# A change to a kernel

A Trainium2 kernel in raw Bass. Each change is traced through the code before it is run; then its result is given, and at the end why.

## The inputs

From the reference program:

~~~python
kernel_name = 'mk_hybrid_d2_jaxref_r8_9a4760'
~~~

The reference program's inputs, by name, type and shape:

~~~text
L0_attn_a_x: float32 [2, 512, 512]
L0_attn_a_Wq_d: float32 [512, 12]
L0_attn_a_bq_d: float32 [12]
L0_attn_a_W_qk: float32 [12, 128]
L0_attn_a_b_qk: float32 [128]
L0_attn_a_Wkv_d: float32 [512, 4]
L0_attn_a_bkv_d: float32 [4]
L0_attn_a_Wv_u: float32 [4, 512]
L0_attn_a_bv_u: float32 [512]
L0_attn_a_Wo: float32 [512, 512]
L0_attn_a_bo: float32 [512]
L0_attn_b_Wq: float32 [4096, 512]
L0_attn_b_Wkr: float32 [512, 512]
L0_attn_b_Wdk: float32 [512, 512]
L0_attn_b_Wupk: float32 [512, 512]
L0_attn_b_Wupv: float32 [1024, 512]
L0_attn_b_Wo: float32 [512, 4096]
L0_ffn_weight: float32 [512, 512]
L0_ffn_bias: float32 [512]
L0_ffn_lora_A: float32 [3, 16, 512]
L0_ffn_lora_B: float32 [3, 512, 16]
L0_ffn_lora_start_indices: int32 [4]
L1_attn_a_wq_a: float32 [192, 512]
L1_attn_a_q_norm_w: float32 [192]
L1_attn_a_wq_b: float32 [6144, 192]
L1_attn_a_wkv_a: float32 [128, 512]
L1_attn_a_kv_norm_w: float32 [64]
L1_attn_a_wkv_b: float32 [8192, 64]
L1_attn_a_wo: float32 [512, 4096]
L1_attn_b_qkv_w: float32 [512, 1536]
L1_attn_b_qkv_b: float32 [1536]
L1_attn_b_out_w: float32 [512, 512]
L1_attn_b_out_b: float32 [512]
L1_ffn_W_base: float32 [512, 512]
L1_ffn_b_base: float32 [512]
L1_ffn_W_router: float32 [8, 512]
L1_ffn_A: float32 [8, 16, 512]
L1_ffn_B: float32 [8, 512, 16]
~~~

## The kernel

This version passes the check below. Parts that the changes do not touch are left out, as marked.

~~~python
from contextlib import ExitStack
import numpy as np
import concourse.bass as bass
from concourse import mybir
F32 = mybir.dt.float32
F32R = mybir.dt.float32r
BF16 = mybir.dt.bfloat16
I32 = mybir.dt.int32
U16 = mybir.dt.uint16
U32 = mybir.dt.uint32
ALU = mybir.AluOpType
ACT = mybir.ActivationFunctionType
AX = mybir.AxisListType
P = 128
BATCH, SEQ, DIM = 2, 512, 512
TILES = BATCH * SEQ // P
QT = SEQ // P
KT = DIM // P
HEADS = 32
LN_EPS = 1e-5
def mm3(pe, out, lhs, rhs, start, stop):
    pe.matmul(out, lhs[0], rhs[0], start=start, stop=False)
    pe.matmul(out, lhs[1], rhs[0], start=False, stop=False)
    return pe.matmul(out, lhs[0], rhs[1], start=False, stop=stop)
def pair(hi, lo, *idx):
    return hi[idx], lo[idx]
class Names:
# ... lines 28 to 30 left out
    def sb(self, name, shape, dt=F32):
        return self.ctx.enter_context(self.nc.sbuf_tensor(f"{self.prefix}_{name}", shape, dt))
    def early(self, name, shape, dt=F32):
        with self.nc.sbuf_tensor(f"{self.prefix}_{name}", shape, dt) as buffer:
            return buffer
    def ps(self, name, shape, dt=F32):
        return self.ctx.enter_context(self.nc.psum_tensor(f"{self.prefix}_{name}", shape, dt))
    def sem(self, name):
        self.sems.append(self.nc.alloc_semaphore(f"{self.prefix}_{name}"))
        return self.sems[-1]
# ... lines 41 to 43 left out
class Norm:
    def __init__(self, n, name, banks, turned=None, xn=None):
# ... lines 46 to 50 left out
        self.turned = [n.ps(f"{name}_turned{i}", [P, KT, P]) for i in range(banks)] if turned is None else turned
        self.s_stats, self.s_aggr, self.s_std, self.s_rstd, self.s_offset = [
            n.sem(f"{name}_{k}") for k in ("stats", "aggr", "std", "rstd", "offset")]
        self.s_xn, self.s_turned, self.s_hi, self.s_lo = [
            n.sem(f"{name}_{k}") for k in ("xn", "turned", "hi", "lo")]
# ... lines 56 to 62 left out
    def factors(self, dve, t):
        dve.wait_ge(self.s_std, t + 1)
        dve.reciprocal(self.rstd[:, t:t + 1], self.std[:, t:t + 1]).then_inc(self.s_rstd, 1)
        dve.wait_ge(self.s_rstd, t + 1)
        dve.scalar_tensor_tensor(self.offset[:, t:t + 1], self.meanvar[:, t, 0:1], -1.0, self.rstd[:, t:t + 1],
                                 ALU.mult, ALU.mult).then_inc(self.s_offset, 1)
# ... lines 69 to 74 left out
    def turn(self, pe, m, t):
        banks = len(self.turned)
        pe.wait_ge(self.s_xn, t + 1)
        if t >= banks:
            pe.wait_ge(self.s_lo, t - banks + 1)
# ... lines 80 to 82 left out
    def hi(self, act, t, into):
        act.wait_ge(self.s_turned, t + 1)
        act.activation(into, self.turned[t % len(self.turned)][:, :, :], ACT.Copy).then_inc(self.s_hi, 1)
    def lo(self, dve, t, into, hi):
        dve.wait_ge(self.s_hi, t + 1)
        dve.tensor_tensor(into, self.turned[t % len(self.turned)][:, :, :], hi.bitcast(F32),
                          ALU.subtract).then_inc(self.s_lo, 1)
def ffn0_chain(nc, m, d, prefix, project=None):
    ADAPTERS, RANK = 3, 16
    filled = list(m.pre_count)
    AR = ADAPTERS * RANK
    with ExitStack() as ctx:
        n = Names(nc, ctx, prefix)
        bias, ones = n.sb("bias", [1, DIM]), n.sb("ones", [2, P])
# ... lines 97 to 115 stand in the diff
            w_of = lambda pre: pre[:, :].rearrange("p (k o) -> p k o", k=KT)
            w_hi = [w_of(m.pre_r[0]), n.sb("w_hi1", [P, KT, DIM], F32R)]
# ... lines 118 to 121 left out
        first, second = Norm(n, "first", banks), Norm(n, "second", banks)
        y = [n.ps(f"y{i}", [P, DIM]) for i in range(2)]
        s_load, s_ones, s_bias, s_blo, s_parts, s_y, s_x = [
# ... lines 125 to 127 left out
        def delta_bank(c):
            return (delta, y[0], y[1])[c][:, :] if c < 3 else delta[:, :]
        @block.sync
        def _(sp):
            sp.dma_start(bias[:, :], d["ffn0_bias"].unsqueeze(0)).then_inc(s_load, 16)
            if project:
# ... lines 134 to 142 stand in the diff
                sp.wait_ge(s_y, QT)
                m.prefetch(sp, 0, m.pre[0][:, 0:KT * 320].rearrange("p (k o) -> p k o", k=KT),
                           d["b1_down"].rearrange("(k p) o -> p k o", p=P))
        @block.gpsimd
        def _(pool):
            pool.memset(ones[:, :], 1.0).then_inc(s_ones, 1)
# ... lines 149 to 159 left out
        def tile_of(turned, t):
            return turned[:, t % 2, :, :]
# ... lines 162 to 164 left out
        def _(act):
            def bias_hi():
                act.wait_ge(s_ones, 1)
# ... lines 168 to 180 stand in the diff
                b, k = divmod(c, KT)
                act.wait_ge(s_merged, c + 1)
                act.activation(w_hi[b][:, k, :], merged[:, c % 2, :], ACT.Copy).then_inc(s_whi, 1)
            def first_hi(t):
                if t >= 2:
# ... lines 186 to 196 stand in the diff
                bias_hi()
                for i in range(TILES + 3):
                    if i >= 3:
                        second.hi(act, i - 3, final(m.xnT_hi, i - 3))
# ... lines 201 to 232 left out
        @block.vector
        def _(dve):
# ... lines 235 to 246 stand in the diff
                if c >= 2:
                    dve.wait_ge(s_wlo, c - 1)
                dve.tensor_tensor(merged[:, c % 2, :], fw[:, c % KT, :], delta_bank(c), ALU.add).then_inc(s_merged, 1)
            def merged_lo(c):
                b, k = divmod(c, KT)
                dve.wait_ge(s_whi, c + 1)
                dve.tensor_tensor(w_lo[b][:, k, :], merged[:, c % 2, :], w_hi[b][:, k, :].bitcast(F32),
                                  ALU.subtract).then_inc(s_wlo, 1)
            def add_first(t):
                dve.wait_ge(s_py, t + 1)
                dve.tensor_tensor(m.x[:, t, :], m.x[:, t, :], p_y[t % 2][:, :], ALU.add).then_inc(s_px, 1)
                dve.wait_ge(s_px, t + 1)
                first.statistics(dve, m, t)
            def add(t):
                dve.wait_ge(s_y, t + 1)
                dve.tensor_tensor(m.x[:, t, :], m.x[:, t, :], y[t % 2][:, :], ALU.add).then_inc(s_x, 1)
                dve.wait_ge(s_x, t + 1)
# ... lines 264 to 273 stand in the diff
                    if 2 <= i <= KT + 1:
                        merged_lo(KT + i - 2)
                    if i >= 3:
                        second.lo(dve, i - 3, final(m.xnT_lo, i - 3), final(m.xnT_hi, i - 3))
                    if 1 <= i <= TILES:
                        first.lo(dve, i - 1, tile_of(xT_lo, i - 1), tile_of(xT_hi, i - 1))
# ... lines 280 to 296 left out
            else:
# ... lines 298 to 303 left out
                for i in range(-1, TILES + 2):
# ... lines 305 to 310 left out
                    if i >= 2:
                        second.lo(dve, i - 2, final(m.xnT_lo, i - 2), final(m.xnT_hi, i - 2))
# ... lines 313 to 316 left out
        @block.tensor
        def _(pe):
# ... lines 319 to 345 stand in the diff
                if c >= 3:
                    pe.wait_ge(s_merged, 1 if c == 3 else c)
                pe.matmul(delta_bank(c), gated_a[:, b, bass.ts(k, P)], lora_b[:, :], start=True, stop=True).then_inc(
                    s_delta, 1)
            def linear(t):
# ... lines 351 to 361 left out
                pe.wait_ge(first.s_hi, t + 1)
# ... lines 363 to 366 left out
                pe.wait_ge(first.s_lo, t + 1)
                for k in range(KT):
                    pe.matmul(y[t % 2][:, :], xT_lo[:, t % 2, k, :], w_hi[b][:, k, :], start=False, stop=False)
                if t == 0:
                    pe.wait_ge(s_ones, 2)
# ... lines 372 to 402 left out
def ffn1_chain(nc, m, d, prefix, project=False):
# ... lines 404 to 406 left out
    HALF = TILES // 2
    AHEAD = 1 if project else 2
    filled = list(m.pre_count)
    with ExitStack() as ctx:
# ... lines 411 to 428 left out
        if project:
            pw = by_k(m.pre[0][:, :])
            pw_hi, pw_lo = n.sb("pw_hi", [P, KT, DIM], F32R), n.sb("pw_lo", [P, KT, DIM], F32R)
            tokT_hi, tokT_lo = n.sb("tokT_hi", [P, 2, KT, P], F32R), n.sb("tokT_lo", [P, 2, KT, P], F32R)
            p_turned, p_y = n.ps("p_turned", [P, KT, P]), n.ps("p_y", [P, DIM])
            s_pwhi, s_pwlo, s_pturned, s_phi, s_plo, s_py, s_px, s_w, s_stored = [
                n.sem(k) for k in ("p_whi", "p_wlo", "p_turned", "p_hi", "p_lo", "p_y", "p_x", "w", "stored")]
        first = Norm(n, "first", 1)
# ... lines 437 to 439 left out
        turned = n.ps("turned", [P, HALF, P])
        y = [n.ps(f"y{i}", [P, DIM]) for i in range(3)]
        s_whi, s_wlo, s_wahi, s_walo, s_wbhi, s_wblo = [n.sem(k) for k in ("whi", "wlo", "wahi", "walo", "wbhi", "wblo")]
# ... lines 443 to 472 left out
        def _(act):
            def first_weights_hi(k):
                act.activation(pw_hi[:, k, :], pw[:, k, :], ACT.Copy).then_inc(s_pwhi, 1)
# ... lines 476 to 538 left out
        def _(dve):
            def first_weights_lo(k):
                dve.wait_ge(s_pwhi, k + 1)
                dve.tensor_tensor(pw_lo[:, k, :], pw[:, k, :], pw_hi[:, k, :].bitcast(F32), ALU.subtract).then_inc(s_pwlo, 1)
# ... lines 543 to 626 left out
            def add(t):
# ... lines 628 to 813 left out
class Units:
# ... lines 815 to 821 left out
        self.turned = [n.ps(f"probsT_ps{i}", [P, QT, P]) for i in range(2)]
# ... lines 823 to 825 left out
            self.recip = n.sb("recip", [P, BATCH, QT, together])
# ... lines 827 to 835 left out
        self.s_scores, self.s_max, self.s_exp, self.s_recip, self.s_turned = [
            n.sem(k) for k in ("scores", "max", "exp", "recip", "turned")]
        self.s_scaled = [n.sem("scaled_even"), n.sem("scaled_odd")]
        self.s_copied = [n.sem("copied_even"), n.sem("copied_odd")]
        self.s_pv, self.s_fill, self.s_hi, self.s_lo = [n.sem(k) for k in ("pv", "fill", "outhi", "outlo")]
# ... lines 841 to 864 left out
    def turn(self, pe, m, i, u, qt):
# ... lines 866 to 907 left out
    def scale(self, eng, i, u, qt):
        eng.wait_ge(self.s_recip, done(i * self.per_turn + u))
        p = self.probs[:, u % 4, 0:self.keys(qt) * P]
        recip = self.recip[:, u % 4:u % 4 + 1]
# ... lines 912 to 923 left out
    def wait_slot(self, eng, i, u, fill):
        turn, h = divmod(u // self.per_batch - 2, self.batches)
        eng.wait_ge(self.s_fill, done(i * self.fills + fill["O", h] + turn * self.fills))
    def lo(self, dve, i, fill, into_lo, into_hi, full):
# ... lines 928 to 948 left out
    def hi(self, act, i, fill, into_hi, full):
        act.wait_ge(self.s_fill, done(i * self.fills + fill))
        act.activation(into_hi, full, ACT.Copy).then_inc(self.s_hi, 1)
class TwoPassUnits(Units):
    def __init__(self, n, fills, together, vdim, probsT_odd):
        self.fills, self.together, self.vdim, self.causal = fills, together, vdim, False
        self.by_query = [n.ps(f"by_query{i}", [P, SEQ]) for i in range(2)]
        self.by_key = [n.ps(f"by_key{i}", [P, SEQ]) for i in range(2)]
# ... lines 957 to 959 left out
        self.recip = n.sb("recip", [P, BATCH, QT, together])
# ... lines 961 to 963 left out
        self.s_scores, self.s_max, self.s_maxT, self.s_shifted, self.s_by_key, self.s_exp = [
            n.sem(k) for k in ("scores", "max", "maxT", "shifted", "by_key", "exp")]
        self.s_fill, self.s_lo, self.s_recip = [n.sem(k) for k in ("fill", "outlo", "recip")]
# ... lines 967 to 997 left out
    def shift(self, dve, i, b, queries):
        dve.wait_ge(self.s_maxT, done(i * BATCH + b))
        dve.tensor_tensor(self.shifted[:, b, :, :].rearrange("p t q -> p (t q)"),
                          self.maxT[:, :, :].rearrange("p t q -> p (t q)"), queries.bitcast(F32),
                          ALU.add).then_inc(self.s_shifted, 1)
    def exponential(self, act, i, b, u, fill):
        act.wait_ge(self.s_by_key, done(self.of(i, b, u)))
        act.wait_ge(self.s_fill, done(i * self.fills + fill - self.fills))
        act.activation(self.probsT[b][:, u // self.together, u % self.together, :, :].rearrange("p t q -> p (t q)"),
# ... lines 1007 to 1013 stand in the diff
    STEPS = TURNS * BATCH
    N = BATCH * SEQ
    NG, NU = 8, QT * G
# ... lines 1017 to 1019 left out
    for step in range(STEPS + 1):
# ... lines 1021 to 1028 left out
    with ExitStack() as ctx:
        n = Names(nc, ctx, prefix)
        down = m.pre[1][:, 0:KT * 2 * P].rearrange("p (k o) -> p k o", k=KT)
        down_hi = m.pre_r[1][:, KT * 2 * P:2 * KT * 2 * P].rearrange("p (k o) -> p k o", k=KT)
        down_lo = n.sb("down_lo", [P, KT, 2 * P], F32R)
# ... lines 1034 to 1041 stand in the diff
        lat_hi, lat_lo = n.sb("lat_hi", [P, N], F32R), n.sb("lat_lo", [P, N], F32R)
        key_part = n.sb("key_part", [P, N], F32R)
        keys = n.sb("keys", [P, N], F32R)
# ... lines 1045 to 1051 stand in the diff
        probsT = [n.sb("probsT", [P, QT, G, QT, P]), m.probsT_odd]
        zeros, s_zeros = n.sb("zeros", [P, P], BF16), n.sem("zeros")
        by_query = [n.ps(f"by_query{i}", [P, 2, SEQ]) for i in range(2)]
        by_key = [n.ps(f"by_key{i}", [P, SEQ]) for i in range(2)]
        aux, out = n.ps("aux", [P, QT, P]), n.ps("out", [P, QT, P])
# ... lines 1057 to 1063 left out
        s_x = [n.sem(f"x{t}") for t in range(TILES)]
        s_starts, s_gate, s_ident, s_const, s_eps = [n.sem(k) for k in ("starts", "gate", "ident", "const", "eps")]
# ... lines 1066 to 1076 stand in the diff
            def load_x(t):
                b, at = divmod(t, QT)
# ... lines 1079 to 1082 left out
            sp.dma_start(m.ident[:, :], d["ident"]).then_inc(s_ident, 16)
            load_x(1)
# ... lines 1085 to 1117 stand in the diff
        def _(act):
            act.wait_ge(s_eps, 1)
            for t in range(TILES + 1):
# ... lines 1121 to 1123 left out
                if t >= 1:
                    norm.hi(act, t - 1, m.xnT_hi[:, :, bass.ts(t - 1, P)])
                if t == 3:
                    act.wait_ge(s_load, 16 * LOADS)
# ... lines 1128 to 1135 stand in the diff
                               bias=down_bias[:, g % 2:g % 2 + 1]).then_inc(s_latev, 1)
            def split_latents(b):
                act.wait_ge(s_latev, 2 * (b + 1))
# ... lines 1139 to 1148 stand in the diff
                    act.wait_ge(s_q, step - 1)
                act.activation(query_part[:, step % 2, :], aux_flat, ACT.Copy, scale=row_kind[:, 2:3])\
                    .then_inc(s_qpart, 1)
            def exponential(step, u):
                kt, j = divmod(u, G)
# ... lines 1154 to 1158 left out
            def output(step):
# ... lines 1160 to 1162 left out
                act.activation(o_sb[:, step % 2, :, :], out[:, :, :], ACT.Copy).then_inc(s_osb, 1)
# ... lines 1164 to 1167 left out
            signed_queries(0)
            latents(3)
# ... lines 1170 to 1177 stand in the diff
                    if g >= 1 and 1 <= step <= STEPS:
                        exponential(step - 1, 2 * g - 2)
# ... lines 1180 to 1185 left out
        def _(dve):
# ... lines 1187 to 1202 left out
            def low_weights(at, lo, full, hi):
                dve.wait_ge(s_hi, at)
                dve.tensor_tensor(lo, full, hi.bitcast(F32), ALU.subtract).then_inc(s_lo, 1)
# ... lines 1206 to 1209 left out
            for t in range(TILES + 1):
# ... lines 1211 to 1214 left out
                if t >= 1:
                    norm.lo(dve, t - 1, m.xnT_lo[:, :, bass.ts(t - 1, P)], m.xnT_hi[:, :, bass.ts(t - 1, P)])
                if t == 4:
# ... lines 1218 to 1233 stand in the diff
            low_latents(0)
            mix_keys(0)
            def mix_queries(step):
                dve.wait_ge(s_qpart, step + 1)
                dve.scalar_tensor_tensor(queries[:, step % 2, :], aux_flat, row_kind[:, 3:4],
                                         query_part[:, step % 2, :].bitcast(F32), ALU.mult,
                                         ALU.add).then_inc(s_q, 1)
            def maximum(step, g):
                qt, a = divmod(g, 2)
                dve.wait_ge(s_by_query, NG * step + g + 1)
# ... lines 1244 to 1247 left out
            def shift(step):
# ... lines 1249 to 1251 left out
                dve.tensor_tensor(shifted[:, step % 2, :], aux_flat, queries[:, step % 2, :].bitcast(F32),
                                  ALU.add).then_inc(s_shifted, 1)
            def to_tokens(step):
# ... lines 1255 to 1267 stand in the diff
                        maximum(step, g)
                    if step == 0 and g == 0:
# ... lines 1270 to 1278 left out
        def _(pe):
            def latents(g, parts=range(KT)):
                pe.wait_ge(norm.s_lo, QT * (g // 2 + 1))
                if g >= 2:
                    pe.wait_ge(s_latev, g - 1)
                for k in parts:
                    last = mm3(pe, proj[g % 2], pair(down_hi, down_lo, slice(None), k, bass.ts(g % 2, P)),
                               pair(m.xnT_hi, m.xnT_lo, slice(None), k, bass.ts(g // 2, SEQ)),
# ... lines 1287 to 1298 stand in the diff
                    kind, step = fills[at]
# ... lines 1300 to 1306 stand in the diff
            def turn_maxima(step):
                pe.wait_ge(s_max, NG * (step + 1))
                aux_free(("M", step))
                for qt in range(QT):
                    last = pe.transpose(aux[:, qt, :], negmax[:, step % 2, qt, :], m.ident[:, :])
                last.then_inc(s_aux, 1)
            def scores(step, g):
                qt, a = divmod(g, 2)
                b = step % BATCH
                if NG * step + g >= 2:
                    pe.wait_ge(s_max, NG * step + g - 1)
                if g == 0:
                    pe.wait_ge(s_q, step + 1)
                    pe.wait_ge(s_kmix, 1 + min(step, 1))
                if step == 0 and g < 2:
                    pe.wait_ge(s_latev, 3 + g)
# ... lines 1323 to 1327 left out
            def scores_by_key(step, u):
                kt, j = divmod(u, G)
                b = step % BATCH
                if NU * step + u >= 2:
                    pe.wait_ge(s_exp, NU * step + u - 1)
# ... lines 1333 to 1345 stand in the diff
                              stop=first is not None)
            def times_v(step, kt):
                turn, b = divmod(step, BATCH)
                pe.wait_ge(s_exp, NU * step + G * (kt + 1))
# ... lines 1350 to 1357 stand in the diff
            def back_to_tokens(step):
                pe.wait_ge(s_osb, step + 1)
                aux_free(("T", step))
                for qt in range(QT):
                    last = pe.transpose(aux[:, qt, :], o_sb[:, step % 2, qt, :], m.ident[:, :])
                last.then_inc(s_aux, 1)
            pe.wait_ge(s_ident, 16)
            for t in range(TILES):
                norm.turn(pe, m, t)
                if t == 5:
                    pe.wait_ge(s_lo, 1)
# ... lines 1369 to 1371 left out
            latents(0, range(2, KT))
            latents(1)
# ... lines 1374 to 1380 stand in the diff
            for step in range(STEPS + 2):
                for g in range(NG):
# ... lines 1383 to 1389 left out
                    if after < NG * STEPS:
                        scores(after // NG, after % NG)
# ... lines 1392 to 1395 left out
                    if g in (4, 6) and 1 <= step <= STEPS:
                        times_v(step - 1, (g - 4) // 2)
# ... lines 1398 to 1404 stand in the diff
                        add_zeros()
                    if g == 5 and step >= 2:
                        back_to_tokens(step - 2)
def attn0b_block(nc, m, d, prefix):
    G, TURNS, HD, ROT = 4, 8, 128, 64
    filled = list(m.pre_count)
    PAIRS = 2
# ... lines 1412 to 1427 left out
        at, p = divmod(r, PAIRS)
        i, t = divmod(at, TILES)
        return at, i, t // QT, t % QT, p
    with ExitStack() as ctx:
# ... lines 1432 to 1452 left out
        negmax, sums, recip = [n.sb(k, [P, 2, PAIRS]) for k in ("negmax", "sums", "recip")]
# ... lines 1454 to 1458 left out
        turned = n.ps("turned", [P, PAIRS, QT, P])
# ... lines 1460 to 1464 left out
        s_proj, s_chi, s_clo, s_krot, s_kadd, s_phi, s_plo, s_v = [
# ... lines 1466 to 1470 left out
        s_wq, s_wo, s_wqhi, s_wqlo, s_wohi, s_wolo = [n.sem(k) for k in ("wq", "wo", "wqhi", "wqlo", "wohi", "wolo")]
        s_c, s_e, s_rope, s_qadd, s_qhi, s_qlo, s_x = [n.sem(k) for k in ("c", "e", "rope", "qadd", "qhi", "qlo", "x")]
        s_scores, s_max, s_exp, s_recip, s_scaled, s_turned, s_pv, s_ohi, s_olo = [
# ... lines 1474 to 1963 left out
def attn1a_block(nc, m, d, prefix):
    G, TURNS = 4, HEADS // 4
    QLORA, LAT, ROT, HD = 192, 64, 64, 128
    filled = list(m.pre_count)
    NA = QLORA + LAT + ROT
    RMS_EPS = 1e-6
    PAIRS = 2
    PER = BATCH * PAIRS * QT
    ROUNDS = TURNS * PER
    GROUPS = TURNS * BATCH * PAIRS
# ... lines 1974 to 2003 left out
    with ExitStack() as ctx:
# ... lines 2005 to 2030 left out
        sums, recip = n.sb("sums", [P, 2, QT, PAIRS]), n.sb("recip", [P, 2, QT, PAIRS])
# ... lines 2032 to 2036 left out
        turned, out = n.ps("turned", [P, QT, P]), n.ps("out", [P, QT, P])
# ... lines 2038 to 2049 left out
        s_scores, s_max, s_exp, s_turned, s_pv, s_recip, s_wide, s_row, s_on, s_ohi, s_olo = [
            n.sem(k) for k in ("scores", "max", "exp", "turned", "pv", "recip", "wide", "row", "on", "ohi", "olo")]
# ... lines 2052 to 2355 left out
                dve.tensor_tensor(wo_lo[:, k, :], aux[FILL["G", i, k] % 2][:, :], wo_hi[:, k, :].bitcast(F32),
                                  ALU.subtract).then_inc(s_glo, 1)
# ... lines 2358 to 2391 left out
        def _(pe):
# ... lines 2393 to 2497 left out
            def turn(r, e):
# ... lines 2499 to 2542 left out
def attn1b_block(nc, m, d, prefix):
    G, TURNS, HD = 4, HEADS // 4, 16
    PAIRS, ROWS = 2, 64
# ... lines 2546 to 2550 left out
    GROUPS = [(3, 0), (2, 0), (3, 1), (2, 1), (1, None), (0, None)]
    BY_KEY = [(0, (0,)), (0, (1,)), (0, (2,)), (0, (3,)), (1, (0,)), (1, (1,)), (1, (2,)), (1, (3,)),
              (2, (0, 2)), (2, (1, 3)), (3, (0, 2)), (3, (1, 3))]
    NG, NU = len(GROUPS), len(BY_KEY)
    EXP_OF_KT = [4, 8, 10, 12]
    fills = []
    for step in range(STEPS + 2):
# ... lines 2558 to 2562 left out
    filled = list(m.pre_count)
    blocks = [(kind, mt, b) for kind in range(KINDS) for mt in range(KT) for b in range(BATCH)]
    with ExitStack() as ctx:
# ... lines 2566 to 2574 left out
            turned_sb = take_sb("turned", [P, 2, SEQ])
# ... lines 2576 to 2583 left out
        bias_v, out_bias = n.sb("bias_v", [P, DIM]), n.sb("out_bias", [P, DIM])
        ident408 = n.sb("ident408", [P, P], BF16)
        values = n.sb("values", [P, TILES, HEADS, 2 * HD])
# ... lines 2587 to 2589 left out
        recip = n.sb("recip", [P, 2, QT, G])
        by_query = [n.ps(f"by_query{i}", [P, 2, SEQ]) for i in range(2)]
        by_key = [n.ps(f"by_key{i}", [P, SEQ]) for i in range(2)]
        aux, out = n.ps("aux", [P, QT, P]), n.ps("out", [P, QT, P])
        proj = [by_query[0][:, 0, :], by_query[1][:, 0, :]]
        s_out_bias, s_biased = n.sem("out_bias"), n.sem("biased")
        s_load, s_w, s_whi, s_wlo, s_zero, s_ones = [n.sem(k) for k in ("load", "w", "whi", "wlo", "zero", "ones")]
        s_rope, s_late = n.sem("rope"), n.sem("late")
        s_proj, s_raw, s_swap, s_cos, s_sin, s_turned, s_hi, s_lo, s_v = [
# ... lines 2599 to 2605 left out
        s_pv, s_osb, s_recip, s_out = [n.sem(k) for k in ("pv", "osb", "recip", "tokens")]
# ... lines 2607 to 2704 left out
        def _(act):
# ... lines 2706 to 2727 left out
            def exponential(step, u):
                kt, js = BY_KEY[u]
# ... lines 2730 to 2763 left out
        def _(dve):
# ... lines 2765 to 2771 left out
            def turn(i):
# ... lines 2773 to 2842 left out
        def _(pe):
# ... lines 2844 to 2860 left out
            def project_values(t):
                if t < 2:
                    pe.wait_ge(s_raw, NB - 1 + t)
                else:
                    pe.wait_ge(s_v, t - 1)
                for k in range(KT):
                    if t == 0:
                        pe.wait_ge(s_wlo, KT * 2 + k + 1)
                    last = mm3(pe, proj[t % 2], pair(m.xnT_hi, m.xnT_lo, slice(None), k, bass.ts(t, P)),
                               pair(w_hi, w_lo, slice(None), 0, k), start=k == 0, stop=k == KT - 1)
                last.then_inc(s_proj, 1)
# ... lines 2872 to 2910 left out
            def scores_by_key(step, u):
                kt, js = BY_KEY[u]
# ... lines 2913 to 2924 left out
            def times_v(step, kt):
                turn, b = divmod(step, BATCH)
# ... lines 2927 to 2935 left out
            def back_to_tokens(step):
                pe.wait_ge(s_osb, step + 1)
# ... lines 2938 to 2950 left out
            pe.wait_ge(s_v, TILES)
# ... lines 2952 to 2974 left out
def lay_out_attention(o, a):
# ... lines 2976 to 2979 left out
    both = np.zeros((DIM, P), np.float32)
    both[:, 0:12], both[:, 32:36] = q, kv
    o["a0_down"] = np.concatenate([rows.reshape(DIM, P), both], 1)
    bias = np.zeros((P, 2), np.float32)
    bias.reshape(4, 32, 2)[:, 0:12, 0] = np.tile(a["L0_attn_a_bkv_d"], 3)
    bias.reshape(4, 32, 2)[:, 12, 0] = 1.0
    bias[0:12, 1], bias[12, 1], bias[32:36, 1] = a["L0_attn_a_bq_d"], 1.0, a["L0_attn_a_bkv_d"]
    bias[36, 1] = 1.0
    o["a0_down_bias"] = bias
    wqk = np.concatenate([a["L0_attn_a_W_qk"], a["L0_attn_a_b_qk"][None]], 0).reshape(13, 8, 4, 1, 4)
# ... lines 2990 to 2996 stand in the diff
    o["b0_kv"] = t(np.stack([a["L0_attn_b_Wdk"], halves(a["L0_attn_b_Wkr"]), upv[0], halves(a["L0_attn_b_Wupk"]),
                             upv[1]]), (0, 2, 1))
    o["b0_q"] = t(a["L0_attn_b_Wq"].reshape(8, DIM, DIM), (0, 2, 1))
    o["b0_o"] = t(a["L0_attn_b_Wo"]).reshape(8, DIM, DIM)
    turned = np.concatenate([np.arange(0, 64, 2), np.arange(1, 64, 2)])
    kva = a["L1_attn_a_wkv_a"]
    o["b1_down"] = t(np.concatenate([a["L1_attn_a_wq_a"], kva[0:64], kva[64:128][turned]], 0))
    tail_twice = np.concatenate([np.arange(192), np.arange(128, 192)])
# ... lines 3005 to 3017 left out
class Model:
    def __init__(self, nc, ctx):
        self.x = ctx.enter_context(nc.sbuf_tensor("x_resident", [P, TILES, DIM], F32))
        with nc.sbuf_tensor("xnT", [P, 2, KT, TILES * P], F32R) as xnT:
            self.xnT_hi, self.xnT_lo = xnT[:, 0], xnT[:, 1]
        self.probsT_odd = ctx.enter_context(nc.sbuf_tensor("probsT_odd", [P, QT, 4, QT, P], F32))
        self.ident = ctx.enter_context(nc.sbuf_tensor("ident_f32", [P, P], F32))
# ... lines 3025 to 3028 left out
        self.pre, self.pre_r = [], []
        for i in range(2):
            with nc.sbuf_tensor(f"pre_r{i}", [P, KT * DIM], F32R) as rounded:
                self.pre_r.append(rounded)
            self.pre.append(ctx.enter_context(nc.sbuf_tensor(f"pre{i}", [P, KT * DIM], F32)))
# ... lines 3034 to 3036 left out
        self.s_pre = [n.sem(f"pre{i}") for i in range(2)]
        self.s_merged = [n.sem(f"merged_{k}") for k in ("hi", "lo")]
        self.pre_count = [0, 0]
    def prefetch(self, eng, i, into, of):
        eng.dma_start(into, of).then_inc(self.s_pre[i], 16)
        self.pre_count[i] += 16
    def wait_pre(self, eng, i, filled):
        eng.wait_ge(self.s_pre[i], filled[i])
# ... lines 3045 to 3051 stand in the diff
        ffn0_chain(nc, m, d, "ffn0_after_b")
        attn1a_block(nc, m, d, "attn1a")
        ffn1_chain(nc, m, d, "ffn1_after_a")
        with nc.sbuf_tensor("attn1b_tok", [P, TILES, DIM], F32) as m.tok:
            attn1b_block(nc, m, d, "attn1b")
            ffn1_chain(nc, m, d, "ffn1_after_b", project=True)
def shape_constants():
    bf16 = lambda x: (x.astype(np.float32).view(np.uint32) >> 16).astype(np.uint16)
# ... lines 3060 to 3077 left out
    first = lambda x: x[:, 0:32]
# ... lines 3079 to 3083 left out
    both, signed = np.concatenate([cos, cos], 1), np.concatenate([-sin, sin], 1)
# ... lines 3085 to 3126 left out
~~~

## The check

Each version is built for the chip and then run in the instruction-level simulator with its race detector on. The run must end, and the outputs must be finite and agree with the reference within bounds. A version can fail by a data race, a semaphore race, a deadlock, NaN or inf, wrong values, a read of memory that it has not written, or a refusal by the build. The simulator fills memory that was never written with NaN and refuses most reads of bytes that still belong to an earlier tile.

## Change 1, to the kernel above

~~~diff
--- before.py
+++ after.py
@@ -97,19 +97,16 @@
         bias_parts, bias_lo, ones_r = n.sb("bias_parts", [2, DIM], F32R), n.sb("bias_lo", [1, DIM], F32R), n.sb(
             "ones_r", [2, P], F32R)
         if project:
-            pw = m.pre[0][:, :].rearrange("p (k o) -> p k o", k=KT)
             fw = m.pre[1][:, :].rearrange("p (k o) -> p k o", k=KT)
-            pw_hi, pw_lo = n.sb("pw_hi", [P, KT, DIM], F32R), n.sb("pw_lo", [P, KT, DIM], F32R)
-            tokT_hi, tokT_lo = n.sb("tokT_hi", [P, 2, KT, P], F32R), n.sb("tokT_lo", [P, 2, KT, P], F32R)
+            tokT_hi, tokT_lo = n.sb("tokT_hi", [P, 2, P], F32R), n.sb("tokT_lo", [P, 2, P], F32R)
             lora_a, lora_b = n.sb("lora_a", [AR, DIM]), n.sb("lora_b", [AR, DIM])
             gated_a = n.sb("gated_a", [AR, BATCH, DIM])
             merged = n.sb("merged", [P, 2, DIM])
             w_hi = [n.sb(f"w_hi{b}", [P, KT, DIM], F32R) for b in range(BATCH)]
             w_lo = [n.sb(f"w_lo{b}", [P, KT, DIM], F32R) for b in range(BATCH)]
-            p_turned, delta = n.ps("p_turned", [P, KT, P]), n.ps("delta", [P, DIM])
+            p_turned, delta = n.ps("p_turned", [P, P]), n.ps("delta", [P, DIM])
             p_y = [n.ps(f"p_y{i}", [P, DIM]) for i in range(2)]
-            s_pwhi, s_pwlo, s_pturned, s_phi, s_plo, s_py, s_px = [
-                n.sem(f"p_{k}") for k in ("whi", "wlo", "turned", "hi", "lo", "y", "x")]
+            s_pturned, s_phi, s_plo, s_py, s_px = [n.sem(f"p_{k}") for k in ("turned", "hi", "lo", "y", "x")]
             s_lora, s_gated, s_delta, s_merged, s_whi, s_wlo, s_stored = [
                 n.sem(k) for k in ("lora", "gated", "delta", "merged", "whi", "wlo", "stored")]
         else:
@@ -134,9 +131,6 @@
                 sp.dma_start(lora_a[:, :], d["lora_a"]).then_inc(s_lora, 16)
                 sp.dma_start(lora_b[:, :], d["lora_b"]).then_inc(s_lora, 16)
             if project:
-                sp.wait_ge(s_pwhi, KT)
-                sp.wait_ge(s_pwlo, KT)
-                m.prefetch(sp, 0, pw, d["b0_kv"][0].rearrange("(k p) o -> p k o", p=P))
                 sp.wait_ge(s_merged, 2 * KT)
                 m.prefetch(sp, 1, fw, d["b0_kv"][1].rearrange("(k p) o -> p k o", p=P))
             else:
@@ -168,13 +162,11 @@
                 act.activation(ones_r[:, :], ones[:, :], ACT.Copy).then_inc(s_ones, 1)
                 act.wait_ge(s_load, 16)
                 act.activation(bias_parts[0:1, :], bias[:, :], ACT.Copy).then_inc(s_bias, 1)
-            def first_weights_hi(k):
-                act.activation(pw_hi[:, k, :], pw[:, k, :], ACT.Copy).then_inc(s_pwhi, 1)
             def tokens_hi(t):
                 act.wait_ge(s_pturned, t + 1)
                 if t >= 2:
                     act.wait_ge(s_py, t - 1)
-                act.activation(tile_of(tokT_hi, t), p_turned[:, :, :], ACT.Copy).then_inc(s_phi, 1)
+                act.activation(tokT_hi[:, t % 2, :], p_turned[:, :], ACT.Copy).then_inc(s_phi, 1)
             def gate(b):
                 act.activation(gated_a[:, b, :], lora_a[:, :], ACT.Copy, scale=m.gate[:, b:b + 1]).then_inc(s_gated, 1)
             def merged_hi(c):
@@ -186,11 +178,7 @@
                     act.wait_ge(s_y, t - 1)
                 first.hi(act, t, tile_of(xT_hi, t))
             if project:
-                m.wait_pre(act, 0, filled)
-                first_weights_hi(0)
                 tokens_hi(0)
-                for k in range(1, KT):
-                    first_weights_hi(k)
                 act.wait_ge(s_lora, 32)
                 for b in range(BATCH):
                     gate(b)
@@ -235,12 +223,9 @@
             def rest_of_bias():
                 dve.wait_ge(s_bias, 1)
                 dve.tensor_tensor(bias_lo[:, :], bias[:, :], bias_parts[0:1, :].bitcast(F32), ALU.subtract).then_inc(s_blo, 1)
-            def first_weights_lo(k):
-                dve.wait_ge(s_pwhi, k + 1)
-                dve.tensor_tensor(pw_lo[:, k, :], pw[:, k, :], pw_hi[:, k, :].bitcast(F32), ALU.subtract).then_inc(s_pwlo, 1)
             def tokens_lo(t):
                 dve.wait_ge(s_phi, t + 1)
-                dve.tensor_tensor(tile_of(tokT_lo, t), p_turned[:, :, :], tile_of(tokT_hi, t).bitcast(F32),
+                dve.tensor_tensor(tokT_lo[:, t % 2, :], p_turned[:, :], tokT_hi[:, t % 2, :].bitcast(F32),
                                   ALU.subtract).then_inc(s_plo, 1)
             def merge(c):
                 dve.wait_ge(s_delta, c + 1)
@@ -264,10 +249,7 @@
                 second.statistics(dve, m, t)
             if project:
                 m.wait_pre(dve, 1, filled)
-                first_weights_lo(0)
                 tokens_lo(0)
-                for k in range(1, KT):
-                    first_weights_lo(k)
                 for i in range(TILES + 3):
                     if 2 <= i <= TILES + 1:
                         add(i - 2)
@@ -319,27 +301,16 @@
             def turn_tokens(t):
                 if t >= 1:
                     pe.wait_ge(s_plo, t)
-                for k in range(KT):
-                    last = pe.transpose(p_turned[:, k, :], m.tok[:, t, bass.ts(k, P)], m.ident[:, :])
-                last.then_inc(s_pturned, 1)
+                pe.transpose(p_turned[:, :], m.tok[:, t, :], m.ident[:, :]).then_inc(s_pturned, 1)
             def project_hi(t):
                 pe.wait_ge(s_phi, t + 1)
                 if t >= 2:
                     pe.wait_ge(s_px, t - 1)
-                for k in range(KT):
-                    if t == 0:
-                        pe.wait_ge(s_pwhi, k + 1)
-                    pe.matmul(p_y[t % 2][:, :], tokT_hi[:, t % 2, k, :], pw_hi[:, k, :], start=k == 0, stop=False)
+                pe.matmul(p_y[t % 2][:, :], tokT_hi[:, t % 2, :], m.po_hi[:, :], start=True, stop=False)
             def project_rest(t):
-                for k in range(KT):
-                    if t == 0:
-                        pe.wait_ge(s_pwlo, k + 1)
-                    pe.matmul(p_y[t % 2][:, :], tokT_hi[:, t % 2, k, :], pw_lo[:, k, :], start=False, stop=False)
+                pe.matmul(p_y[t % 2][:, :], tokT_hi[:, t % 2, :], m.po_lo[:, :], start=False, stop=False)
                 pe.wait_ge(s_plo, t + 1)
-                for k in range(KT):
-                    last = pe.matmul(p_y[t % 2][:, :], tokT_lo[:, t % 2, k, :], pw_hi[:, k, :], start=False,
-                                     stop=k == KT - 1)
-                last.then_inc(s_py, 1)
+                pe.matmul(p_y[t % 2][:, :], tokT_lo[:, t % 2, :], m.po_hi[:, :], start=False, stop=True).then_inc(s_py, 1)
             def adapters(c):
                 b, k = divmod(c, KT)
                 pe.wait_ge(s_gated, b + 1)
@@ -1007,7 +978,8 @@
                        self.by_key[u % 2][:, :], ACT.Exp).then_inc(self.s_exp, 1)
 def attn0a_block(nc, m, d, prefix):
     QLAT, KVLAT, HD = 12, 4, 16
-    VROWS = slice(32, 32 + KVLAT + 1)
+    VROWS = slice(32, 64)
+    VW = 32
     ROWS = 3 * KVLAT
     MAX_ROW, GROUP = ROWS, 32
     G, TURNS = 4, HEADS // 4
@@ -1034,8 +1006,10 @@
         down_bias = n.sb("down_bias", [P, 2])
         wqk = n.sb("wqk", [QLAT + 1, TURNS * P])
         wqk_hi, wqk_lo = n.sb("wqk_hi", [QLAT + 1, TURNS * P], F32R), n.sb("wqk_lo", [QLAT + 1, TURNS * P], F32R)
-        wv = n.sb("wv", [P, DIM])
-        wv_hi, wv_lo = n.sb("wv_hi", [P, DIM], F32R), n.sb("wv_lo", [P, DIM], F32R)
+        wv = n.sb("wv", [P, KT, VW])
+        bv = n.sb("bv", [P, KT, P])
+        wo = n.sb("wo", [P, KT, DIM])
+        merged, bias_v = n.sb("merged", [P, DIM]), n.sb("bias_v", [P, DIM])
         out_bias = n.sb("out_bias", [P, DIM])
         row_kind = n.sb("row_kind", [P, 4])
         lat = m.pre[0][:, :].rearrange("p (g t) -> p g t", g=2)
@@ -1045,7 +1019,7 @@
         query_part = n.sb("query_part", [P, 2, SEQ], F32R)
         queries = n.sb("queries", [P, 2, SEQ], F32R)
         shifted = n.sb("shifted", [P, 2, SEQ], F32R)
-        values = n.sb("values", [P, TILES, HEADS, 2 * HD])
+        values = n.sb("values", [P, TILES, VW])
         negmax = n.sb("negmax", [P, 2, QT, P])
         recip = n.sb("recip", [P, 2, QT, G])
         o_sb = n.sb("o_sb", [P, 2, QT, P])
@@ -1066,11 +1040,12 @@
         s_out_bias, s_biased = n.sem("out_bias"), n.sem("biased")
         s_load, s_ones, s_hi, s_lo, s_lat, s_latev, s_kmix, s_vps, s_v = [
             n.sem(k) for k in ("load", "ones", "hi", "lo", "lat", "latev", "kmix", "vps", "vready")]
+        s_wo, s_merged, s_merged_copy, s_both = [n.sem(k) for k in ("wo", "merged", "merged_copy", "both_biases")]
         s_aux, s_qpart, s_q, s_shifted = [n.sem(k) for k in ("aux", "qpart", "q", "shifted")]
         s_by_query, s_max, s_by_key, s_exp = [n.sem(k) for k in ("by_query", "max", "by_key", "exp")]
         s_pv, s_osb, s_recip, s_out = [n.sem(k) for k in ("pv", "osb", "recip", "tokens")]
         block = ctx.enter_context(nc.Block(no_gpsimd_drain=True))
-        LOADS = 5
+        LOADS = 4
         aux_flat = aux[:, :, :].rearrange("p t q -> p (t q)")
         @block.sync
         def _(sp):
@@ -1085,33 +1060,37 @@
             load_x(2)
             sp.dma_start(down[:, :, :], d["a0_down"].rearrange("(k p) o -> p k o", p=P)).then_inc(s_load, 16)
             load_x(3)
-            for dst, name in ((down_bias[:, :], "a0_down_bias"), (wqk[:, :], "a0_wqk"), (wv[VROWS, :], "a0_wv"),
-                              (row_kind[:, :], "a0_row_kind")):
+            for dst, name in ((down_bias[:, :], "a0_down_bias"), (wqk[:, :], "a0_wqk"), (row_kind[:, :], "a0_row_kind")):
                 sp.dma_start(dst, d[name]).then_inc(s_load, 16)
             for t in range(4, TILES):
                 load_x(t)
             sp.dma_start(m.ident16[:, :].bitcast(U16), d["ident16"]).then_inc(s_const, 16)
             sp.dma_start(m.mask[:, :, :].bitcast(U16), d["mask"]).then_inc(s_const, 16)
+            sp.dma_start(wo[:, :, :], d["a0_wo"].rearrange("(k p) o -> p k o", p=P)).then_inc(s_wo, 16)
+            sp.dma_start(wv[:, :, :], d["a0_wv"].rearrange("(k p) c -> p k c", p=P)).then_inc(s_wo, 16)
+            sp.dma_start(bv[:, :, :], d["a0_bv"].rearrange("(k p) c -> p k c", p=P)).then_inc(s_wo, 16)
             sp.dma_start(out_bias[:, :], d["a0_bo"].partition_broadcast(P)).then_inc(s_out_bias, 16)
-            sp.wait_ge(s_lo, 5)
+            sp.wait_ge(s_lo, 4)
             sp.wait_ge(s_lat, 4)
             m.prefetch(sp, 1, m.pre[1][:, :].rearrange("p (k o) -> p k o", k=KT),
                        d["ffn0_w"].rearrange("(k p) o -> p k o", p=P))
-            sp.wait_ge(s_hi, 7)
+            sp.wait_ge(s_hi, 6)
             sp.wait_ge(s_kmix, 2)
+            sp.wait_ge(s_vps, 2)
             m.prefetch(sp, 0, m.pre[0][:, :].rearrange("p (k o) -> p k o", k=KT),
-                       d["a0_wo"].rearrange("(k p) o -> p k o", p=P))
+                       d["b0_kv"][0].rearrange("(k p) o -> p k o", p=P))
         @block.gpsimd
         def _(pool):
             pool.memset(m.eps[:, :], LN_EPS).then_inc(s_eps, 1)
             pool.memset(zeros[:, :], 0.0).then_inc(s_zeros, 1)
             pool.memset(negmax[:, :, :, :], 0.0).then_inc(s_ones, 1)
-            pool.memset(values[:, :, :, HD:2 * HD], 0.0).then_inc(s_ones, 1)
-            pool.wait_ge(s_ones, 2)
-            pool.memset(values[:, :, :, HD:HD + 1], 1.0).then_inc(s_ones, 1)
+            pool.wait_ge(s_merged_copy, 2)
+            pool.tensor_tensor(m.po_lo[:, :], merged[:, :], m.po_hi[:, :].bitcast(F32), ALU.subtract)
             pool.wait_ge(s_out_bias, 16)
+            pool.wait_ge(s_merged_copy, 3)
+            pool.tensor_tensor(out_bias[:, :], out_bias[:, :], bias_v[:, :], ALU.add).then_inc(s_both, 1)
             pool.wait_ge(norm.s_xn, TILES)
-            pool.wait_ge(s_kmix, 2)
+            pool.wait_ge(s_both, 1)
             for t in range(TILES):
                 pool.tensor_tensor(m.x[:, t, :], m.x[:, t, :], out_bias[:, :], ALU.add).then_inc(s_biased, 1)
         @block.scalar
@@ -1128,8 +1107,6 @@
                     act.activation(down_hi[:, :, :], down[:, :, :], ACT.Copy).then_inc(s_hi, 1)
                 if t == 4:
                     act.activation(wqk_hi[:, :], wqk[:, :], ACT.Copy).then_inc(s_hi, 1)
-                if t == 5:
-                    act.activation(wv_hi[VROWS, :], wv[VROWS, :], ACT.Copy).then_inc(s_hi, 1)
             def latents(g):
                 act.wait_ge(s_lat, g + 1)
                 act.activation(lat[:, g % 2, bass.ts(g // 2, SEQ)], proj[g % 2], ACT.Identity,
@@ -1139,10 +1116,16 @@
                 act.activation(lat_hi[:, bass.ts(b, SEQ)], lat[:, 1, bass.ts(b, SEQ)], ACT.Copy).then_inc(s_hi, 1)
                 act.activation(key_part[:, bass.ts(b, SEQ)], lat[:, 0, bass.ts(b, SEQ)], ACT.Copy,
                                scale=row_kind[:, 0:1]).then_inc(s_hi, 1)
-            def copy_values(t):
-                act.wait_ge(s_vps, t + 1)
-                act.activation(values[:, t, :, 0:HD], by_key[t % 2][:, :].rearrange("p (h x) -> p h x", x=HD),
+            def copy_values():
+                act.wait_ge(s_vps, BATCH)
+                act.activation(values[:, :, :], out[:, 0:BATCH, :].rearrange("p b (t c) -> p (b t) c", c=VW),
                                ACT.Copy).then_inc(s_v, 1)
+            def copy_merged():
+                act.wait_ge(s_merged, 1)
+                act.activation(merged[:, :], by_key[0][:, :], ACT.Copy).then_inc(s_merged_copy, 1)
+                act.activation(m.po_hi[:, :], by_key[0][:, :], ACT.Copy).then_inc(s_merged_copy, 1)
+                act.wait_ge(s_merged, 2)
+                act.activation(bias_v[:, :], by_key[1][:, :], ACT.Copy).then_inc(s_merged_copy, 1)
             def signed_queries(step):
                 act.wait_ge(s_aux, FILL["Q", step])
                 if step >= 2:
@@ -1170,8 +1153,10 @@
             split_latents(1)
             for step in range(STEPS + 2):
                 for g in range(NG):
-                    if step == 0:
-                        copy_values(g)
+                    if step == 0 and g == 1:
+                        copy_values()
+                    if step == 0 and g == NG - 1:
+                        copy_merged()
                     if g == 0 and step >= 2:
                         exponential(step - 2, NU - 2)
                         exponential(step - 2, NU - 1)
@@ -1218,16 +1203,14 @@
                     low_weights(1, down_lo[:, :, :], down[:, :, :], down_hi[:, :, :])
                 if t == 5:
                     low_weights(2, wqk_lo[:, :], wqk[:, :], wqk_hi[:, :])
-                if t == 6:
-                    low_weights(3, wv_lo[VROWS, :], wv[VROWS, :], wv_hi[VROWS, :])
             def low_latents(b):
                 half = bass.ts(b, SEQ)
-                dve.wait_ge(s_hi, 4 + 2 * b)
+                dve.wait_ge(s_hi, 3 + 2 * b)
                 dve.tensor_tensor(lat_lo[:, half], lat[:, 1, half], lat_hi[:, half].bitcast(F32),
                                   ALU.subtract).then_inc(s_lo, 1)
             def mix_keys(b):
                 half = bass.ts(b, SEQ)
-                dve.wait_ge(s_hi, 5 + 2 * b)
+                dve.wait_ge(s_hi, 4 + 2 * b)
                 dve.scalar_tensor_tensor(keys[:, half], lat[:, 0, half], row_kind[:, 1:2],
                                          key_part[:, half].bitcast(F32), ALU.mult, ALU.add).then_inc(s_kmix, 1)
             choose_adapters()
@@ -1255,13 +1238,13 @@
                 turn, b = divmod(step, BATCH)
                 dve.wait_ge(s_aux, FILL["T", step])
                 x = aux[:, :, :].rearrange("p t (g x) -> p t g x", g=G)
-                dve.reciprocal(recip[:, step % 2, :, :], x[:, :, :, HD]).then_inc(s_recip, 1)
+                dve.reciprocal(recip[:, step % 2, :, :], x[:, :, :, KVLAT]).then_inc(s_recip, 1)
                 dve.wait_ge(s_recip, step + 1)
-                dve.tensor_tensor(m.tok[:, b * QT:(b + 1) * QT, bass.ts(turn, G * HD)].rearrange(
-                    "p t (g x) -> p t g x", g=G), x[:, :, :, 0:HD],
-                    recip[:, step % 2, :, :].unsqueeze(3).broadcast_to([P, QT, G, HD]), ALU.mult).then_inc(s_out, 1)
+                dve.tensor_tensor(m.tok[:, b * QT:(b + 1) * QT, bass.ts(turn, G * KVLAT)].rearrange(
+                    "p t (g x) -> p t g x", g=G), x[:, :, :, 0:KVLAT],
+                    recip[:, step % 2, :, :].unsqueeze(3).broadcast_to([P, QT, G, KVLAT]), ALU.mult).then_inc(s_out, 1)
             mix_queries(0)
-            dve.wait_ge(s_ones, 3)
+            dve.wait_ge(s_ones, 1)
             for step in range(STEPS + 2):
                 for g in range(NG):
                     if step < STEPS:
@@ -1287,12 +1270,22 @@
                                start=k == 0, stop=k == KT - 1)
                     if k == KT - 1:
                         last.then_inc(s_lat, 1)
-            def project_values(t):
-                pe.wait_ge(s_lo, 4 + t // QT)
-                if t >= 2:
-                    pe.wait_ge(s_v, t - 1)
-                mm3(pe, by_key[t % 2][:, :], pair(lat_hi, lat_lo, VROWS, bass.ts(t, P)),
-                    pair(wv_hi, wv_lo, VROWS), start=True, stop=True).then_inc(s_vps, 1)
+            def turn_values(b):
+                pe.wait_ge(s_latev, 2 * (b + 1))
+                for at in range(QT):
+                    last = pe.transpose(out[:, b, bass.ts(at, VW)], lat[VROWS, 1, bass.ts(b * QT + at, P)],
+                                        m.ident[VROWS, VROWS])
+                last.then_inc(s_vps, 1)
+            def merge(k):
+                if k == 0:
+                    pe.wait_ge(s_wo, 48)
+                last = pe.matmul(by_key[0][bass.ts(k, VW), :], wv[:, k, :], wo[:, k, :], start=True, stop=True)
+                if k == KT - 1:
+                    last.then_inc(s_merged, 1)
+            def merge_bias(k):
+                last = pe.matmul(by_key[1][:, :], bv[:, k, :], wo[:, k, :], start=k == 0, stop=k == KT - 1)
+                if k == KT - 1:
+                    last.then_inc(s_merged, 1)
             def aux_free(fill):
                 at = FILL[fill] - 2
                 if at >= 0:
@@ -1300,7 +1293,7 @@
                     pe.wait_ge({"Q": s_q, "M": s_shifted, "T": s_out}[kind], step + 1)
             def project_queries(step):
                 turn, b = divmod(step, BATCH)
-                pe.wait_ge(s_lo, 4 + min(step, 1))
+                pe.wait_ge(s_lo, 3 + min(step, 1))
                 aux_free(("Q", step))
                 mm3(pe, aux_flat, pair(wqk_hi, wqk_lo, slice(None), bass.ts(turn, P)),
                     pair(lat_hi, lat_lo, slice(0, QLAT + 1), bass.ts(b, SEQ)), start=True, stop=True).then_inc(s_aux, 1)
@@ -1333,13 +1326,16 @@
                 if u == 0:
                     pe.wait_ge(s_shifted, step + 1)
                 if step == 0 and u == 0:
-                    pe.wait_ge(s_v, TILES)
+                    pe.wait_ge(s_merged_copy, 3)
                 rows = slice(GROUP * j, GROUP * (j + 1))
                 pe.matmul(by_key[u % 2][:, :], keys[rows, bass.ts(b * QT + kt, P)], shifted[rows, step % 2, :],
                           start=True, stop=True).then_inc(s_by_key, 1)
             def add_zeros(first=None):
-                if first is not None and first >= 1:
-                    pe.wait_ge(s_osb, first)
+                if first is not None:
+                    if first >= 1:
+                        pe.wait_ge(s_osb, first)
+                    else:
+                        pe.wait_ge(s_v, 1)
                 for _ in range(3):
                     pe.matmul(out[:, 0:2, :].rearrange("v t q -> v (t q)"), zeros[:, :],
                               m.mask[:, :, :].rearrange("p e x -> p (e x)"), start=first is not None,
@@ -1350,8 +1346,8 @@
                 if kt == 0 and step >= 1:
                     pe.wait_ge(s_osb, step)
                 for j in range(G):
-                    last = pe.matmul(out[2 * HD * j:2 * HD * (j + 1), :, :].rearrange("v t q -> v (t q)"),
-                                     values[:, b * QT + kt, G * turn + j, :],
+                    last = pe.matmul(out[VW * j:VW * (j + 1), :, :].rearrange("v t q -> v (t q)"),
+                                     values[:, b * QT + kt, :],
                                      probsT[step % 2][:, kt, j, :, :].rearrange("p t q -> p (t q)"),
                                      start=kt == 0, stop=kt == QT - 1)
                 last.then_inc(s_pv, 1)
@@ -1374,7 +1370,7 @@
             latents(2)
             project_queries(0)
             latents(3)
-            pe.wait_ge(s_ones, 3)
+            pe.wait_ge(s_ones, 1)
             pe.wait_ge(s_zeros, 1)
             pe.wait_ge(s_const, 32)
             scores(0, 0)
@@ -1398,7 +1394,13 @@
                     if g == 1 and step + 1 < STEPS:
                         project_queries(step + 1)
                     if step == 0:
-                        project_values(g)
+                        if g < BATCH:
+                            turn_values(g)
+                        elif g < 4:
+                            merge(2 * g - 4)
+                            merge(2 * g - 3)
+                        else:
+                            merge_bias(g - 4)
                     if g == 3 and 1 <= step <= STEPS:
                         add_zeros(first=step - 1)
                     if g in (5, 7) and 1 <= step <= STEPS or g == 1 and step >= 2:
@@ -2990,7 +2992,11 @@
     spread = np.zeros((13, 8, 4, 8, 4), np.float32)
     spread[:, :, :, 0:3, :] = wqk
     o["a0_wqk"] = spread.reshape(13, 8 * P)
-    o["a0_wv"] = np.concatenate([a["L0_attn_a_Wv_u"], a["L0_attn_a_bv_u"][None]], 0)
+    wv = np.zeros((4, 8, 16, 8, 4), np.float32)
+    for h in range(8):
+        wv[:, h, :, h, :] = t(a["L0_attn_a_Wv_u"].reshape(4, 4, 8, 16)[:, :, h], (1, 2, 0))
+    o["a0_wv"] = wv.reshape(DIM, 32)
+    o["a0_bv"] = np.repeat(a["L0_attn_a_bv_u"][:, None], P, 1)
     o["a0_wo"], o["a0_bo"] = a["L0_attn_a_Wo"], a["L0_attn_a_bo"]
     halves = lambda w: t(w.reshape(4, 2, 2, 32, DIM), (0, 2, 1, 3, 4)).reshape(DIM, DIM)
     upv = a["L0_attn_b_Wupv"].reshape(2, DIM, DIM)
@@ -3045,7 +3051,9 @@
 def build(nc, d):
     with ExitStack() as ctx:
         m = Model(nc, ctx)
-        with nc.sbuf_tensor("attn0a_tok", [P, TILES, DIM], F32) as m.tok:
+        with nc.sbuf_tensor("attn0a_tok", [P, TILES, P], F32) as m.tok, \
+                nc.sbuf_tensor("attn0a_out_hi", [P, DIM], F32R) as m.po_hi, \
+                nc.sbuf_tensor("attn0a_out_lo", [P, DIM], F32R) as m.po_lo:
             attn0a_block(nc, m, d, "attn0a")
             ffn0_chain(nc, m, d, "ffn0_after_a", project=True)
         attn0b_block(nc, m, d, "attn0b")
~~~

### Trace

1. Hunks in order.
- ffn0 allocations: `pw`, `pw_hi/lo`, `s_pwhi/lo` go; `tokT_*` become [P,2,P], `p_turned` [P,P].
- ffn0 SP: the `b0_kv[0]` prefetch into `pre[0]` goes.
- ffn0 ACT, DVE: `first_weights_*` and `m.wait_pre(act, 0, filled)` go.
- ffn0 PE: one transpose per tile, three matmuls on `m.po_hi/po_lo`.
- attn0a: `VROWS` 32:64; new `wv`, `bv`, `wo`, `merged`, `bias_v`; `values` [P,8,32]; four new semaphores; `LOADS = 4`.
- SP: three loads on `s_wo`; thresholds lowered; `pre[0]` prefetch is now `b0_kv[0]`.
- Pool: `values` memsets go; `po_lo` and `out_bias += bias_v` added; `s_kmix` wait replaced by `s_both`.
- ACT: `copy_values`, `copy_merged`. DVE: thresholds, `KVLAT` columns. PE: `turn_values`, `merge`, `merge_bias`, new waits.
- Host: `a0_wv` [512,32], `a0_bv` [512,128]. Build: `m.tok` [P,8,P], `po_hi`, `po_lo`.

2. Counts. `s_load`: `down`, `down_bias`, `wqk`, `row_kind` = 4 = `LOADS`. `s_hi`: down_hi 1, wqk_hi 2, lat_hi(0) 3, key_part(0) 4, lat_hi(1) 5, key_part(1) 6; `3 + 2 * b`, `4 + 2 * b` and SP's 6 match. `s_lo`: 1, 2, then lat_lo 3, 4; `3 + min(step, 1)` and SP's 4 match. `s_ones` has one increment, waited at 1. `s_wo` is waited only at the full 48.

3. `turn_values`. Input `lat[32:64, 1, 128 columns]` and `m.ident[32:64, 32:64]` both start at partition 32; output `out[:, b, 32at:32at+32]` is [128,32] fp32. `s_latev >= 2(b+1)` covers latents g = 1 and 3, which write `lat[:, 1]` on all partitions. Rows 32:36 hold kv, row 36 is 0 + bias 1.0, rows 37:63 are 0, so column `KVLAT` = 4 is the ones column. Does the prefetch overwrite `lat` early? `sp.wait_ge(s_vps, 2)` holds it behind both turns. `copy_values` waits `s_vps >= 2`; the view `p b (t c) -> p (b t) c` has b step 128 = 4 × 32, giving t = 4b + at as `times_v` indexes it. The next writer of `out`, `add_zeros(first=0)`, waits `s_v >= 1`. ACT reaches `copy_values` at step 0, g = 1, and PE issues the second turn at g = 1 without needing it, so no cycle is visible.

4. `merge`. `wv[:, k, :]` is [128,32], `wo[:, k, :]` [128,512], outputs on partitions 0, 32, 64, 96 of `by_key[0]` for k = 0..3 (g = 2 gives 0, 1; g = 3 gives 2, 3). Each `start=True` clears only its own quadrant. Row 32k + 4h + c is head 8k + h, latent c; `m.tok` column is 16·turn + 4j + c = 4·head + c, which agrees. `merge_bias` g = 4..7 gives k = 0..3, one group in `by_key[1]`; softmax rows sum to one, so bv·Wo as a bias is right. `s_merged` goes 1, then 2, as `copy_merged` waits. The first `scores_by_key` waits `s_merged_copy >= 3`, so both banks are drained before reuse.

5. `act.activation(m.po_hi, by_key[0], Copy)` writes F32R as `down_hi` does from an fp32 source; ACT may read PSUM. Pool's `tensor_tensor(m.po_lo, merged, m.po_hi.bitcast(F32))` has only SBUF operands, all from partition 0, behind `s_merged_copy >= 2`. Whether GpSimd may write float32r, the Trainium skill does not say; this stays an open build risk.

6. Is the `po_lo` write ordered before its reader? It carries no `then_inc`, and the block is `nc.Block(no_gpsimd_drain=True)`. The reader is `pe.matmul(p_y..., tokT_hi, m.po_lo...)` in `project_rest`, in the next block, with no wait of its own. A chain runs through later Pool instructions: `s_both`, then Pool's own wait for it. The Trainium skill, "GPSIMD Engine Reference", says an instruction completes when all eight cores have finished, each core is strict about its own partitions, and consecutive Pool instructions are no barrier between cores. Core k handles its share of the `po_lo` write before its share of the `out_bias` add, so the completion of the later one, which increments `s_both`, covers the earlier write too. The suspicion stays partly open: a checker that counts only explicit increments sees an unordered Pool write and PE read.

7. The removed `pool.wait_ge(s_kmix, 2)`. It guarded `pool.tensor_tensor(m.x[:, t, :], m.x[:, t, :], out_bias...)`. `s_xn >= TILES` covers ACT's reads of `m.x`. DVE's reads (statistics, issued before `mix_keys(0)`) were covered by `s_kmix`. New chain: `s_merged_copy >= 3` ← `s_merged` 2 ← `merge_bias(3)`, issued on PE after `scores(0, 0)`, which waits `s_kmix >= 1` and `s_q >= 1`. Both are incremented on DVE after `choose_adapters()`. So Pool's adds start after `mix_keys(0)` completed; `s_kmix` 1 already follows `choose_adapters`, and `mix_keys(1)` does not read `m.x`. The guard survives transitively.

8. `out_bias` on Pool: DMA wait 16, `bias_v` wait 3, add increments `s_both`, and `pool.wait_ge(s_both, 1)` precedes its readers. Ordered.

9. The `pre[0]` prefetch. Before, `pre_count[0]` rose once in attn0a and once in ffn0; now once, with `b0_kv[0]`, and `attn0b_block` takes `filled` at entry, so its wait covers that load. Does ffn0 with `project` touch `pre[0]`? `w_of(m.pre_r[0])` stands in the `else` branch only. Previously ACT waited `s_pre[0]` at the old count in ffn0; the removal leaves one DMA in flight on that semaphore, waited in attn0b in lines left out. `lat` readers (s_hi 6, s_kmix 2, s_vps 2, s_lo 4) all precede the issue.

10. ffn0 loop. t = 0: transpose [128,128] into `p_turned`, ACT copy after `s_pturned` 1, DVE after `s_phi` 1, next transpose after `s_plo >= t`. `p_y[t % 2]`: start, add, stop; reuse at t = 2 behind `s_px >= 1`, at t = 7 behind 6. `po_hi` was written by ACT with an increment PE waited for (`s_merged_copy` 3). `m.tok` columns 16·turn for turn 0..7 fill all 128.

11. Space. attn0a loses `values` 32 KiB → 1 KiB, `wv*` 6 KiB, `tok` 16 → 4 KiB, and gains about 19 KiB; ffn0 shrinks. PSUM allocations do not grow in bank count.

12. Same-engine neighbours. ACT's three copies in `copy_merged` write distinct tensors, and each reads a bank that no other engine touches then. PE row tile at partition 32 (transposes into `out`) and scores write different banks. Within `out`, transposes use one row tile.

13. Weighing. Counts, layouts and PSUM reuse all close. Two risks remain, neither certain on the printed lines: the unsignalled `po_lo` write in a block without GpSimd drain (step 6), and the float32r output on Pool (step 5). The riskiest access is the `po_lo` write; what covers it on Pool is the next Pool instruction's `then_inc(s_both, 1)`, followed by `pool.wait_ge(s_both, 1)`. The forecast leans narrowly to a pass, with a data race on `po_lo` as the likeliest failure.

Verdict before the run: it passes the check (chance of passing: 50 in 100).

### Result

The version passed the check.

## Why change 1 passed

A near version failed with a data race:

~~~text
PsumBankConflict: PSUM bank conflict (core 0): PE WRITE(attn0a_out) and the earlier Activation READ(attn0a_out) both use PSUM bank 7, partitions 0-31, and nothing orders them: the earlier instruction is Activation instruction #36 and engine PE is only synchronized with Activation instructions through #34.
Prior Instruction I-177 : ACT Activation wait:S[attn0a_vps]>=1 out=[dt.float32@attn0a_values_set:[[256, 128], [1, 128]]] in=[dt.float32@attn0a_out_set:[[512, 128], [1, 128]], 0, 1, 0] func=ActivationFunctionType.Copy  update:S[attn0a_vready]++1
[cut]
~~~

From that version to this one:

~~~diff
--- before.py
+++ after.py
@@ -1117,7 +1117,7 @@
                 act.activation(key_part[:, bass.ts(b, SEQ)], lat[:, 0, bass.ts(b, SEQ)], ACT.Copy,
                                scale=row_kind[:, 0:1]).then_inc(s_hi, 1)
-            def copy_values(b):
-                act.wait_ge(s_vps, b + 1)
-                act.activation(values[:, b * QT:(b + 1) * QT, :], out[:, b, :].rearrange("p (t c) -> p t c", c=VW),
+            def copy_values():
+                act.wait_ge(s_vps, BATCH)
+                act.activation(values[:, :, :], out[:, 0:BATCH, :].rearrange("p b (t c) -> p (b t) c", c=VW),
                                ACT.Copy).then_inc(s_v, 1)
             def copy_merged():
@@ -1155,6 +1155,5 @@
                 for g in range(NG):
                     if step == 0 and g == 1:
-                        copy_values(0)
-                        copy_values(1)
+                        copy_values()
                     if step == 0 and g == NG - 1:
                         copy_merged()
@@ -1337,5 +1336,5 @@
                         pe.wait_ge(s_osb, first)
                     else:
-                        pe.wait_ge(s_v, BATCH)
+                        pe.wait_ge(s_v, 1)
                 for _ in range(3):
                     pe.matmul(out[:, 0:2, :].rearrange("v t q -> v (t q)"), zeros[:, :],
~~~

The tightest place is the PSUM tile `out` at step 0. `out` is `[P, QT, P]` fp32, 512 values or 2 KiB per partition, so it is one bank. `turn_values(0)` writes columns 0:128 of it and `turn_values(1)` columns 128:256, on all 128 partitions, and ACT copies both into `values`.

The rule comes from the Trainium skill, "PSUM — Partial Sum Buffer": two engines on one bank × quadrant collide even on disjoint columns, so the guard goes by bank. The message agrees.

Here `act.wait_ge(s_vps, BATCH)` holds the single copy until both turns have completed, and `pe.wait_ge(s_v, 1)` holds `add_zeros(first=0)` until the copy has completed.

In the near version `copy_values(0)` waited only `s_vps >= 1`, the `wait:S[attn0a_vps]>=1` printed for I-177. That read of `out[:, 0, :]` shared bank 7 with a PE write that had no wait on `s_v`. The message does not print the PE instruction; it is likely a transpose of `turn_values(1)`, whose only wait is `s_latev >= 4`. The old `project_values` alternated `by_key[t % 2]` behind `pe.wait_ge(s_v, t - 1)`.

The pass comes from the simulator; a chip is not run.

The trace in hindsight. Step 3 decided it, quoting `s_vps >= 2` and `s_v >= 1`, though it never said that both halves of `out` share one bank.

The result settles step 5's doubt: the build accepts the float32r output on Pool. On step 6, the race detector reported nothing for the unsignalled `m.po_lo` write, and the chip is not run.

Steps 7, 9 and 12 rested on left-out lines: the body of `choose_adapters`, attn0b's wait on `pre[0]`, and PE's other work at step 0.

To carry over. When PE fills slices of one PSUM tile in turns and another engine copies them out, size the tile against the 2 KiB bank. If the slices share a bank and quadrant, each copy must be ordered after the PE writes before it, and the next PE write must be ordered after that copy.
